# Swin layers, a bidirectional GRU and a routed mixture of experts

A Trainium2 kernel in raw Bass, and a series of changes to it. Each change is traced through the code, then its result is given.

The program runs Swin attention layers (`swin`), a normalisation pass (`prepare`), a GRU over both directions (`gru`) and a gated mixture of eight experts (`mixture`), each written as one instruction stream per engine and ordered by semaphores. In `mixture` a pair of 48-token tiles `u` in (0, 1) is one step, there are 33 steps, and `pairs` interleaves the 18 slots of `body` for step `n` with `front` for step `n + 1`. `front` mixes the GRU history, normalises it, computes router logits and top-rank weights, and PE transposes those weights so that ACT can keep them in `ct[par][u]` and, scaled by 4096 in fp16, in rows 0 to 15 of `cs[par][u]`; DVE writes the rounding remainder into rows 32 to 47. In `body` PE spreads one expert's weight over bank `W` with `sel16` and `cs`, ACT applies Gelu to `U[u]`, DVE multiplies the two into `hm[u]`, and PE accumulates the expert's output in `Y[u]`. Setup is published through `ready`: DVE increments it once after scaling `gw` and `mv` and twice while filling `sel16`.

## The inputs

The reference program's inputs, by name, type and shape:

~~~text
x: float32 [16, 1, 224, 224]
txt: float32 [16, 32, 64]
L0_tok_pe_w: float32 [64, 1, 4, 4]
L0_tok_pe_b: float32 [64]
L0_tok_pe_ng: float32 [64]
L0_tok_pe_nb: float32 [64]
L0_tok_n1g: float32 [2, 64]
L0_tok_n1b: float32 [2, 64]
L0_tok_qkv_w: float32 [2, 192, 64]
L0_tok_qkv_b: float32 [2, 192]
L0_tok_rpb: float32 [2, 169, 8]
L0_tok_proj_w: float32 [2, 64, 64]
L0_tok_proj_b: float32 [2, 64]
L0_tok_n2g: float32 [2, 64]
L0_tok_n2b: float32 [2, 64]
L0_tok_w1: float32 [2, 256, 64]
L0_tok_b1: float32 [2, 256]
L0_tok_w2: float32 [2, 64, 256]
L0_tok_b2: float32 [2, 64]
L0_attn_ln_g: float32 [64]
L0_attn_ln_b: float32 [64]
L0_attn_fwd_w_ih: float32 [192, 64]
L0_attn_fwd_w_hh: float32 [192, 64]
L0_attn_fwd_b_ih: float32 [192]
L0_attn_fwd_b_hh: float32 [192]
L0_attn_rev_w_ih: float32 [192, 64]
L0_attn_rev_w_hh: float32 [192, 64]
L0_attn_rev_b_ih: float32 [192]
L0_attn_rev_b_hh: float32 [192]
L0_attn_gate_w: float32 [64, 128]
L0_attn_gate_b: float32 [64]
L0_attn_out_w: float32 [64, 64]
L0_attn_out_b: float32 [64]
L0_ffn_router_w: float32 [8, 64]
L0_ffn_w1: float32 [8, 64, 64]
L0_ffn_b1: float32 [8, 64]
L0_ffn_w2: float32 [8, 64, 64]
L0_ffn_b2: float32 [8, 64]
~~~

## The kernel

This version passes the check below. Parts that the changes do not touch are left out, as marked.

~~~python
import concourse.bass as bass
from concourse import mybir
from contextlib import ExitStack
F32 = mybir.dt.float32
F16 = mybir.dt.float16
ACT = mybir.ActivationFunctionType
ALU = mybir.AluOpType
AX = mybir.AxisListType
NIMG, HB, C = 16, 8, 64
WS, GRID = 7, 56
SHIFT = WS // 2
NTOK = GRID * GRID
NTXT = 32
S = NTOK + NTXT
NW = GRID // WS
SC = WS * GRID
WT = WS * WS
NH, HD = 8, 8
KP = 64
EPS = 1e-5
LN_EXP = "natural_log_exp_and_others"
N1G, N1B, N2G, N2B, QB, KB, VB, PB, B2, B1 = range(10)
LV = 13
PEB, PEG, PENB = 2 * LV, 2 * LV + 1, 2 * LV + 2
NVEC = 2 * LV + 3
WQ, WK, WV, WP, W1, W2 = 0, 1, 2, 3, 4, 8
LW = 12
def swin(nc, patches, wts, pew, vec, rpb, amask, hmask, consts, tok1, tok2):
    with ExitStack() as ctx:
        def sb(name, shape, dt=F32):
            return ctx.enter_context(nc.sbuf_tensor(name, shape, dt))
        def bank(name):
            return ctx.enter_context(nc.psum_tensor(name, [128, 512], F32))
        def sem(name):
            return ctx.enter_context(nc.semaphore(name))
# ... lines 36 to 59 left out
        R, RP = 4, 6
# ... lines 61 to 68 left out
        G = [bank(f"G{u}") for u in (0, 1)]
        O = [bank(f"O{u}") for u in (0, 1)]
        P = [bank(f"P{u}") for u in (0, 1)]
        T = [bank(f"T{u}") for u in (0, 1)]
# ... lines 73 to 100 left out
        SUM_LAG, PROB_LAG, T_LAG, AV_LAG = 2, 3, 5, 6
        NS = 2 * 16
        def steps(eng, body, between=None):
            with eng.Fori(0, NW) as s:
                with eng.Fori(0, 4) as q:
# ... lines 106 to 139 left out
            def body(layer, s, q, wraps):
                n = layer * NS + s * 4 + q
                for u in (0, 1):
                    sp.wait_ge(x_free, n * 2 + u + 1)
                    src, dst = (patches, px[u]) if layer == 0 else (tok1, x[u])
                    for at, c0, c1 in ends(0, s, q, u, False) if layer == 0 else ends(1, s, q, u, wraps):
                        sp.dma_start(dst[:, c0:c1], src[:, bass.ds(at, c1 - c0)]).then_inc(loaded[u], 16)
                for u in (0, 1):
                    sp.wait_ge(x_free, n * 2 + u + 3)
                    out = tok1 if layer == 0 else tok2
                    for at, c0, c1 in ends(layer, s, q, u, wraps):
                        sp.dma_start(out[:, bass.ds(at, c1 - c0)], xo[u][:, c0:c1]).then_inc(stored[u], 16)
# ... lines 152 to 159 left out
        def _(pe):
# ... lines 161 to 174 left out
            def norm(k, m, wait_input):
# ... lines 176 to 178 left out
                for u in (0, 1):
                    pe.wait_ge(squared[k], m + u + 1)
                    mm(O[u][:, 0:SC], mean[:], sq[u][:], start=True, stop=True).then_inc(var_ready[k], 1)
            def body(layer, s, q, wraps):
                n = layer * NS + s * 4 + q
                m = n * 2
                W = lambda blk: w[:, layer, blk, :]
# ... lines 186 to 237 left out
                for u in (0, 1):
                    pe.wait_ge(normed["2"], m + u + 1)
                    for c in range(4):
                        if u == 1:
                            pe.wait_ge(gelu_done, m * 4 + c + 1)
                        mm((T + P)[c][:, 0:SC], W(W1 + c), xn[u][:, 0:SC], start=True, stop=True).then_inc(up_done, 1)
                for u in (0, 1):
                    pe.wait_ge(gelu_done, (m + u) * 4 + 4)
                    for c in range(4):
                        last = mm(O[u][:, 0:SC], W(W2 + c), gh[u][:, c, :], start=c == 0, stop=c == 3)
                    last.then_inc(down_done, 1)
            steps(pe, body)
        @block.scalar
        def _(act):
            A = nc.scalar.activation
            act.wait_ge(consts_ready, 1)
            def norm(k, m):
# ... lines 255 to 257 left out
                for u in (0, 1):
                    act.wait_ge(var_ready[k], m + u + 1)
                    A(lnv[u][:], O[u][:, 0:SC], ACT.Ln, bias=eps[:]).then_inc(log_ready[k], 1)
                    act.wait_ge(log_ready[k], m + u + 1)
                    A(rs[u][:], lnv[u][:], ACT.Exp, scale=-0.5).then_inc(rstd_ready[k], 1)
            def body(layer, s, q, wraps):
                n = layer * NS + s * 4 + q
                m = n * 2
                act.preload_act_table_set(LN_EXP)
                if layer == 0:
                    norm("p", m)
                norm("1", m)
                for u in (0, 1):
                    act.wait_ge(q_done, m + u + 1)
                    for h in (0, 1):
                        r = slice(64 * h, 64 * h + 64)
                        last = A(qbd[u][r, :, 64 * h:64 * h + WT], O[u][r, 0:SC].rearrange("p (w t) -> p w t", t=WT),
                                 ACT.Identity, bias=vf[r, layer, 0:1], scale=float(HD) ** -0.5)
                    last.then_inc(q_kept, 1)
                for u in (0, 1):
                    for b in (0, 1):
                        act.wait_ge(v_done, (m + u) * 2 + b + 1)
                        src = P[b][0:KP, :].rearrange("p (w h j e d) -> p w h j e d", w=4, h=2, j=4, e=2)
                        dst = vz[u][:, 4 * b:4 * b + 4].rearrange("p w (j s) -> p w j s", j=4)
                        for e in (0, 1):
                            r = slice(64 * e, 64 * e + 64)
                            for h in (0, 1):
                                c = 64 * h + HD * e
                                last = A(dst[r, :, :, c:c + HD], src[:, :, h, :, e, :], ACT.Copy)
                        last.then_inc(v_kept, 1)
                for i in range(16 + AV_LAG):
                    if i < 16:
                        act.wait_ge(shifted, m * 8 + i + 1)
                        A(ex[i % R][:], s2[i % R][:], ACT.Exp).then_inc(exps, 1)
                    if 0 <= i - T_LAG < 16:
                        j = i - T_LAG
                        act.wait_ge(transposed, m * 8 + j + 1)
                        A(pt[j % 2][:].rearrange("p a b -> p (a b)"), T[j % 2][:], ACT.Copy).then_inc(pt_kept, 1)
                    if i >= AV_LAG and (i - AV_LAG) % 4 == 3:
                        u, b = (i - AV_LAG) // 8, (i - AV_LAG) % 8 // 4
                        act.wait_ge(attended, (m + u) * 2 + b + 1)
                        for h in (0, 1):
                            r = slice(64 * h, 64 * h + 64)
                            last = A(ot[u][r, b * 4 * WT:(b + 1) * 4 * WT].rearrange("p (w t) -> p w t", t=WT),
                                     O[b][r, :].rearrange("p (w t) -> p w t", t=128)[:, :, 64 * h:64 * h + WT], ACT.Copy)
                        last.then_inc(o_kept, 1)
                for u in (0, 1):
                    act.wait_ge(projected, m + u + 1)
                    A(lnv[u][:], G[u][:, 0:SC], ACT.Identity, bias=vf[:, layer, 3:4]).then_inc(proj_biased, 1)
                norm("2", m)
                for u in (0, 1):
                    for c in range(4):
                        act.wait_ge(up_done, (m + u) * 4 + c + 1)
                        A(gh[u][:, c, :], (T + P)[c][:, 0:SC], ACT.Gelu, bias=vf[:, layer, 4 + c:5 + c]).then_inc(gelu_done, 1)
            steps(act, body)
        @block.gpsimd
        def _(pool):
            TT = nc.gpsimd.tensor_tensor
            def body(layer, s, q, wraps):
                n = layer * NS + s * 4 + q
                m = n * 2
                for i in range(16 + PROB_LAG):
                    if i < 16:
                        pool.wait_ge(max_ready, m * 8 + i + 1)
                        TT(s2[i % R][:], s1[i % R][:], mx[i % R][:].unsqueeze(2).broadcast_to([128, NH, WT]),
                           ALU.subtract).then_inc(shifted, 1)
                    if i >= PROB_LAG:
                        j = i - PROB_LAG
                        if j >= RP:
                            pool.wait_ge(transposed, m * 8 + j - RP + 1)
                        pool.wait_ge(rcp_ready, m * 8 + j + 1)
                        TT(pn[j % RP][:, :, 0:WT], ex[j % R][:], rc[j % R][:].unsqueeze(2).broadcast_to([128, NH, WT]),
                           ALU.mult).then_inc(probs, 1)
            pool.wait_ge(consts_ready, 1)
            steps(pool, body)
        @block.vector
        def _(dve):
            V = nc.vector
# ... lines 336 to 358 left out
            def body(layer, s, q, wraps):
# ... lines 360 to 362 left out
                if layer == 0:
                    for u in (0, 1):
                        dve.wait_ge(embedded, m + u + 1)
                        V.tensor_scalar(x[u][:], G[u][:, 0:SC], col(PEB), None, ALU.add).then_inc(emb_biased, 1)
                    for u in (0, 1):
                        dve.wait_ge(rstd_ready["p"], m + u + 1)
# ... lines 369 to 384 left out
                for i in range(16 + SUM_LAG):
# ... lines 386 to 393 left out
                    if i >= SUM_LAG:
                        j = i - SUM_LAG
                        dve.wait_ge(exps, m * 8 + j + 1)
                        V.tensor_reduce(sm[j % R][:], ex[j % R][:], AX.X, ALU.add).then_inc(sum_ready, 1)
                        dve.wait_ge(sum_ready, m * 8 + j + 1)
                        V.reciprocal(rc[j % R][:], sm[j % R][:]).then_inc(rcp_ready, 1)
                for u in (0, 1):
                    dve.wait_ge(proj_biased, m + u + 1)
# ... lines 402 to 407 left out
                for u in (0, 1):
                    dve.wait_ge(down_done, m + u + 1)
                    dve.wait_ge(stored[u], n * 32 + 1)
                    V.scalar_tensor_tensor(xo[u][:], O[u][:, 0:SC], col(layer * LV + B2), x[u][:],
# ... lines 412 to 419 left out
ROW = GRID * HB
HSCALE = 4096.0
WSCALE = 256.0
T16 = 16
NBLK = S // T16
def prepare(nc, consts, tok, txt, xparts, resid):
    Q = 4
    with ExitStack() as ctx:
        def sb(name, shape, dt=F32):
            return ctx.enter_context(nc.sbuf_tensor("b_" + name, shape, dt))
        def sem(name):
            return ctx.enter_context(nc.semaphore("b_" + name))
# ... lines 432 to 436 left out
        G = [ctx.enter_context(nc.psum_tensor(f"b_G{u}", [128, 512], F32)) for u in range(Q)]
        O = [ctx.enter_context(nc.psum_tensor(f"b_O{u}", [128, 512], F32)) for u in range(Q)]
# ... lines 439 to 448 left out
        def by_image(t, nt):
            return t[:, 0:HB * nt].rearrange("p (b t) -> p t b", t=nt)
# ... lines 451 to 453 left out
        def _(sp):
# ... lines 455 to 460 left out
            def store(tile, u, nt):
                sp.wait_ge(done, tile + 1)
                at = bass.ds(tile * ROW, HB * nt)
                for dst, t in ((xparts[0], xa[u]), (xparts[1], xb[u]), (resid, res[u])):
# ... lines 465 to 479 left out
        def _(pe):
            pe.wait_ge(consts_loaded, 32)
            def body(n, us, nt):
                m, w = n * Q, HB * nt
                for u in us:
                    pe.wait_ge(loaded[u], 16 * n + 16)
                    nc.tensor.matmul(G[u][:, 0:w], center[:], x[u][:, 0:w], start=True, stop=True).then_inc(centered, 1)
                for u in us:
                    pe.wait_ge(squared, m + u + 1)
                    nc.tensor.matmul(O[u][:, 0:w], mean[:], sq[u][:, 0:w], start=True, stop=True).then_inc(var_ready, 1)
            tiles(pe, body)
        @block.scalar
        def _(act):
            A = nc.scalar.activation
            act.wait_ge(ready, 1)
            act.preload_act_table_set(LN_EXP)
            def body(n, us, nt):
                m, w = n * Q, HB * nt
                for u in us:
                    act.wait_ge(centered, m + u + 1)
                    A(sq[u][:, 0:w], G[u][:, 0:w], ACT.Square).then_inc(squared, 1)
                for u in us:
                    act.wait_ge(var_ready, m + u + 1)
                    A(l1[u][:, 0:w], O[u][:, 0:w], ACT.Ln, bias=eps[:, 0:1])
                    A(l2[u][:, 0:w], O[u][:, 0:w], ACT.Ln, bias=eps[:, 1:2], scale=1.0 + EPS).then_inc(logs, 1)
                    act.wait_ge(logs, m + u + 1)
                    A(r1[u][:, 0:w], l1[u][:, 0:w], ACT.Exp, scale=-0.5)
                    A(r2[u][:, 0:w], l2[u][:, 0:w], ACT.Exp, scale=-0.5).then_inc(rstd, 1)
            tiles(act, body)
        @block.vector
        def _(dve):
            V = nc.vector
            V.memset(eps[:, 0:1], EPS)
            V.memset(eps[:, 1:2], EPS * EPS)
            for u in range(Q):
                V.memset(l1[u][:, 0:1], 0.0).then_inc(stored[u], 1)
            V.memset(res[0][:], 0.0).then_inc(ready, 1)
            dve.wait_ge(ready, 1)
            def body(n, us, nt):
                m = n * Q
                for u in us:
                    dve.wait_ge(rstd, m + u + 1)
                    dve.wait_ge(stored[u], n * 48 + 1)
                    c = by_image(G[u], nt)
                    V.scalar_tensor_tensor(by_token(xa[u], nt), c, HSCALE, by_image(r2[u], nt), ALU.mult, ALU.mult).then_inc(hi, 1)
                    V.scalar_tensor_tensor(by_token(xs[u], nt), c, HSCALE, by_image(r2[u], nt), ALU.mult, ALU.mult).then_inc(full, 1)
                    V.tensor_tensor(by_token(l1[u], nt), c, by_image(r1[u], nt), ALU.mult).then_inc(norm1, 1)
                    dve.wait_ge(full, m + u + 1)
                    V.tensor_tensor(xb[u][:, 0:HB * nt], xs[u][:, 0:HB * nt], xa[u][:, 0:HB * nt], ALU.subtract)
                    dve.wait_ge(norm1, m + u + 1)
                    V.tensor_tensor(by_token(res[u], nt), by_token(l1[u], nt), by_image(x[u], nt), ALU.add).then_inc(done, 1)
            tiles(dve, body)
def gru(nc, consts, wih, whh, gvec, xparts, hist):
    B, T = NIMG, T16
    with ExitStack() as ctx:
        def sb(name, shape, dt=F32):
            return ctx.enter_context(nc.sbuf_tensor("g_" + name, shape, dt))
        def sem(name):
            return ctx.enter_context(nc.semaphore("g_" + name))
# ... lines 539 to 558 left out
        RZ = [ctx.enter_context(nc.psum_tensor(f"g_RZ{u}", [128, 2, T, B], F32)) for u in (0, 1)]
        NX = [ctx.enter_context(nc.psum_tensor(f"g_NX{u}", [128, T, B, 2], F32)) for u in (0, 1)]
        BP = ctx.enter_context(nc.psum_tensor("g_BP", [128, 512], F32))
# ... lines 562 to 576 left out
        def _(sp):
            for dst, src in ((wi[:].rearrange("p a b c -> p (a b c)"), wih), (flat(wh[:]), whh), (vecs[:], gvec),
                             (ident[:], consts[0])):
                sp.dma_start(dst, src).then_inc(weights_loaded, 16)
            def load(k, u):
                for p in (0, 1):
                    sp.dma_start(flat(x[:, u, 0, p]), xparts[p][:, bass.ds(k * (T * HB), T * HB)]).then_inc(x_loaded[u], 16)
                    sp.dma_start(flat(x[:, u, 1, p]), xparts[p][:, bass.ds((NBLK - 1 - k) * (T * HB), T * HB)])\
                        .then_inc(x_loaded[u], 16)
            load(0, 0)
            load(1, 1)
            def body(i, first, last):
                for u in (0, 1):
                    k = i * 2 + u
                    sp.wait_ge(h_ready, (k + 1) * T)
                    sp.dma_start(hist[:, bass.ds(k * (T * B), T * B)], flat(h[:, u])).then_inc(h_stored, 16)
                    if not last:
                        load(k + 2, u)
            blocks(sp, body)
            sp.wait_ge(h_stored, 16 * NBLK)
        PROJ = [(g, d, half, w, p) for g in range(3) for d in (0, 1) for half in (0, 1)
                for w, p in ((wi1, 0), (wi2, 0), (wi1, 1))]
        @block.tensor
        def _(pe):
            def mm(dst, a, b, start=False):
                return nc.tensor.matmul(dst, a, b, start=start, stop=True, skip_group_check=True)
# ... lines 603 to 606 left out
            last.then_inc(bias_products, 1)
            pe.wait_ge(ready, 1)
            def set_biases(u):
                for bank, c in ((RZ[u], 0), (NX[u], 2)):
# ... lines 611 to 633 left out
            def body(i, first, last):
                for u in (0, 1):
                    k = i * 2 + u
                    more = not (last and u == 1)
                    for j in range(T):
                        s = k * T + j
                        if more and j == 0:
                            pe.wait_ge(x_loaded[1 - u], (i + 1 + u) * 64)
                            set_biases(1 - u)
                        if more and j > 0:
                            for q in range(3 * (j - 1), min(3 * j, len(PROJ))):
                                project(1 - u, q)
                        if more or j < T - 1:
                            to = (u, j + 1) if j < T - 1 else (1 - u, 0)
                            pe.wait_ge(zh1_ready, s + 1)
                            state(zh1, *to, low=False)
                            pe.wait_ge(zh2_ready, s + 1)
                            state(zh2, *to, low=True)
                            pe.wait_ge(zn1_ready, s + 1)
                            state(zn1, *to, low=False)
                            pe.wait_ge(zn2_ready, s + 1)
                            state(zn2, *to, low=True, last=True)
            blocks(pe, body)
        @block.scalar
        def _(act):
            unscale = 1.0 / (HSCALE * WSCALE)
            def body(i, first, last):
                for u in (0, 1):
                    for j in range(T):
                        s = (i * 2 + u) * T + j
                        act.wait_ge(gates_ready, s + 1)
                        nc.scalar.activation(rz[:, :, :, 1], RZ[u][:, :, j, :], ACT.Sigmoid, scale=unscale).then_inc(rz_ready, 1)
                        act.wait_ge(rz_ready, s + 1)
                        nc.scalar.activation(omz[:], rz[:, 1, :, 1], ACT.Identity, scale=-HSCALE, bias=one_s[:])
                        act.wait_ge(pre_n_ready, s + 1)
                        nc.scalar.activation(n_[:], pre_n[:, :, 1], ACT.Tanh, scale=unscale).then_inc(n_ready, 1)
            blocks(act, body)
        @block.vector
        def _(dve):
            V = nc.vector
# ... lines 674 to 699 left out
            for e, q in ((0, 3), (1, 2)):
                chain(V.tensor_scalar(side[:, :, e], side[:, :, e], bias[:, q:q + 1], None, ALU.add))
            chain(V.tensor_copy(bias1[:], bias_f[:]))
            V.tensor_tensor(bias2[:], bias_f[:], bias1[:], ALU.subtract).then_inc(ready, 1)
            def body(i, first, last):
                for u in (0, 1):
                    k = i * 2 + u
                    for j in range(T):
                        s = k * T + j
                        before = h[:, u, j - 1] if j else h[:, 1 - u, T - 1]
                        dve.wait_ge(rz_ready, s + 1)
                        dve.wait_ge(nh_ready, s + 1)
                        V.tensor_tensor_scan(pre_n[:].rearrange("p b e -> p (b e)"), rz[:, 0].rearrange("p b e -> p (b e)"),
                                             NX[u][:, j].rearrange("p b e -> p (b e)"), 0.0, ALU.mult, ALU.add)\
                            .then_inc(pre_n_ready, 1)
                        if not (first and s == 0):
                            dve.wait_ge(h_ready, s)
                        V.tensor_tensor(zh1[:], rz[:, 1, :, 1], before, ALU.mult).then_inc(zh1_ready, 1)
                        V.tensor_tensor(zh[:], rz[:, 1, :, 1], before, ALU.mult).then_inc(zh_ready, 1)
                        dve.wait_ge(zh_ready, s + 1)
                        V.tensor_tensor(zh2[:], zh[:], zh1[:], ALU.subtract).then_inc(zh2_ready, 1)
                        dve.wait_ge(n_ready, s + 1)
                        V.tensor_tensor(zn1[:], n_[:], omz[:], ALU.mult).then_inc(zn1_ready, 1)
                        V.tensor_tensor(zn[:], n_[:], omz[:], ALU.mult).then_inc(zn_ready, 1)
                        dve.wait_ge(zn_ready, s + 1)
                        V.tensor_tensor(zn2[:], zn[:], zn1[:], ALU.subtract).then_inc(zn2_ready, 1)
                        if j == 0 and not first:
                            dve.wait_ge(h_stored, 16 * (k - 1))
                        V.tensor_tensor(h[:, u, j], zn[:], zh[:], ALU.add).then_inc(h_ready, 1)
            blocks(dve, body)
NE = 8
TT = 48
TC = TT * HB
CH = TC // 128
MSTEP = S // TT // 2
MV_OB, MV_GB, MV_B1 = 0, 1, 2
def mixture(nc, consts, gru_w, out_w, router, wexp, b2w, sel_c, mvec, low_c, rank_c, hist, resid, out):
    with ExitStack() as ctx:
        def sb(name, shape, dt=F32):
            return ctx.enter_context(nc.sbuf_tensor("m_" + name, shape, dt))
        def sem(name):
            return ctx.enter_context(nc.semaphore("m_" + name))
        def bank(name):
            return ctx.enter_context(nc.psum_tensor("m_" + name, [128, 512], F32))
        two = lambda name, shape: [sb(f"{name}{u}", shape) for u in (0, 1)]
        ident, center, mean = sb("ident", [128, 128]), sb("center", [128, 128]), sb("mean", [128, 128])
        gw = sb("gw", [128, 3, C])
        ow, rw, we = sb("ow", [128, 128]), sb("rw", [128, 2 * NE]), sb("we", [128, NE, 2, 128])
        bw, sel = sb("bw", [2 * NE, 128]), sb("sel", [2 * NE, NE, 128])
        mv, low, rank_at = sb("mv", [128, 10]), sb("low", [128, NE, NE]), sb("rank_at", [128, NE])
        eps = sb("eps", [128, 1])
        fr, rev = two("fr", [128, TT, NIMG]), two("rev", [128, TT, NIMG])
        res, th, p = two("res", [128, TC]), two("th", [128, TC]), two("p", [128, TC])
        h2, sq, lnv, rs = (two(k, [128, TC]) for k in ("h2", "sq", "lnv", "rs"))
        xn, base = ([two(f"{k}{i}", [128, TC]) for i in (0, 1)] for k in ("xn", "base"))
        G6 = CH * 2
        lg, lx, lexp, rank, chosen, comb = (two(k, [128, G6, NE]) for k in ("lg", "lx", "lexp", "rank", "chosen", "comb"))
        beat = two("beat", [128, G6, NE, NE])
        rk2 = two("rk2", [128, G6, NE])
        lmx, lsum, lrc = (two(k, [128, G6]) for k in ("lmx", "lsum", "lrc"))
        ct = [two(f"ct{i}", [2 * NE, TC]) for i in (0, 1)]
        cs = [[sb(f"cs{i}{u}", [48, TC], F16) for u in (0, 1)] for i in (0, 1)]
        sel16 = sb("sel16", [48, NE, 128], F16)
        hg, hm = two("hg", [128, TC]), two("hm", [128, TC])
        y = two("y", [128, TC])
        A_, B_, L, W = (bank(k) for k in "ABLW")
        U, Y = ([bank(f"{k}{u}") for u in (0, 1)] for k in "UY")
        weights_loaded, scaled, ready = sem("weights_loaded"), sem("scaled"), sem("ready")
        loaded, stored = [sem("loaded0"), sem("loaded1")], [sem("stored0"), sem("stored1")]
        names = ("aligned gate_done tanh_done gated mixed summed centered squared var_ready log_ready rstd_ready normed "
                 "based routed logits_kept max_ready less_max beat_ready beat_upper ranks_a rank_ready lexp_ready chosen_ready "
                 "kept_exp sum_ready rcp_ready comb_ready comb_t comb_kept comb_split up_done spread gelu_done weighted down_done done").split()
        on = {k: sem(k) for k in names}
        block = ctx.enter_context(nc.Block())
        SLOTS, LATER = 2 * NE + 2, 6
        def pairs(eng, body, front):
            for i in range(SLOTS):
                front(0, 0, i)
            with eng.Fori(0, (MSTEP - 1) // 2) as k:
                for par in (0, 1):
                    n = 2 * k + par
                    body(n, par, lambda i: front(n + 1, 1 - par, i))
            body(MSTEP - 1, 0, lambda i: None)
        @block.sync
        def _(sp):
            flat = lambda t: t.rearrange("p a b -> p (a b)")
            for dst, src in ((ident[:], consts[0]), (center[:], consts[1]), (mean[:], consts[2]), (flat(gw[:]), gru_w),
                             (ow[:], out_w), (rw[:], router), (we[:].rearrange("p a b c -> p (a b c)"), wexp), (bw[:], b2w),
                             (flat(sel[:]), sel_c), (mv[:], mvec), (flat(low[:]), low_c), (rank_at[:], rank_c)):
                sp.dma_start(dst, src).then_inc(weights_loaded, 16)
            def load(t, u):
# ... lines 791 to 798 left out
            def store(n):
                for u in (0, 1):
                    t = n * 2 + u
                    sp.wait_ge(on["done"], t + 3)
                    sp.dma_start(out[:, bass.ds(t * TC, TC)], y[u][:]).then_inc(stored[u], 16)
            load(0, 0)
# ... lines 805 to 813 left out
        @block.gpsimd
        def _(pool):
            def front(n, par, i):
                for u in (0, 1):
                    if i - LATER * u == 5:
                        pool.wait_ge(on["normed"], n * 2 + u + 1)
                        nc.gpsimd.tensor_tensor(base[par][u][:], h2[u][:], xn[par][u][:], ALU.add).then_inc(on["based"], 1)
            def body(n, par, ahead):
                for i in range(SLOTS):
                    ahead(i)
            pairs(pool, body, front)
        @block.tensor
        def _(pe):
            def mm(dst, a, b, start=True, stop=True, **k):
                return nc.tensor.matmul(dst, a, b, start=start, stop=stop, **k)
            pe.wait_ge(ready, 3)
            def front(n, par, i):
                for u in (0, 1):
                    t, k = n * 2 + u, i - LATER * u
                    if k == 0:
                        pe.wait_ge(loaded[u], n * 48 + 48)
                        pe.wait_ge(on["aligned"], t + 1)
                        if not (isinstance(t, int) and t == 0):
                            pe.wait_ge(on["normed"], t)
                        for w, bk in ((0, A_), (1, B_)):
                            for half in (0, 1):
                                last = mm(bk[C * half:C * half + C, 0:TC], gw[:, w, :], fr[u][:, :, HB * half:HB * half + HB])
                        last.then_inc(on["gate_done"], 1)
                    if k == 1:
                        pe.wait_ge(on["gated"], t + 1)
                        for half in (0, 1):
                            mm(A_[C * half:C * half + C, 0:TC], gw[:, 2, :], fr[u][:, :, HB * half:HB * half + HB])
                        mm(A_[:, 0:TC], ow[:], p[u][:], start=False, skip_group_check=True).then_inc(on["mixed"], 1)
                    if k == 2:
                        pe.wait_ge(on["summed"], t + 1)
                        mm(B_[:, 0:TC], center[:], h2[u][:]).then_inc(on["centered"], 1)
                    if k == 3:
                        pe.wait_ge(on["squared"], t + 1)
                        mm(A_[:, 0:TC], mean[:], sq[u][:]).then_inc(on["var_ready"], 1)
                    if k == 5:
                        pe.wait_ge(on["normed"], t + 1)
                        if not (isinstance(t, int) and t == 0):
                            pe.wait_ge(on["comb_kept"], t)
                        for c in range(CH):
                            last = mm(L[:, 2 * NE * c:2 * NE * (c + 1)], xn[par][u][:, 128 * c:128 * (c + 1)], rw[:])
                        last.then_inc(on["routed"], 1)
                    if k == 10:
                        pe.wait_ge(on["comb_ready"], t + 1)
                        for c in range(CH):
                            last = nc.tensor.transpose(L[0:2 * NE, 128 * c:128 * (c + 1)],
                                                       comb[u][:, 2 * c:2 * c + 2, :].rearrange("p a b -> p (a b)"), ident[:])
                        last.then_inc(on["comb_t"], 1)
            def body(n, par, ahead):
                m = n * 2
                for i in range(SLOTS):
                    if i >= 2:
                        e, u = (i - 2) // 2, i % 2
                        pe.wait_ge(on["weighted"], m * NE + i - 2 + 1)
                        last = mm(Y[u][:, 0:TC], we[:, e, 1, :], hm[u][:], start=False, stop=e == NE - 1)
                        if e == NE - 1:
                            last.then_inc(on["down_done"], 1)
                    if i < 2 * NE:
                        e, u = i // 2, i % 2
                        mm(U[u][:, 0:TC], we[:, e, 0, :], xn[par][u][:]).then_inc(on["up_done"], 1)
                        if e == 0:
                            pe.wait_ge(on["comb_kept"], m + u + 1)
                            pe.wait_ge(on["done"], m + u + 1)
                            mm(Y[u][:, 0:TC], bw[:], ct[par][u][:], stop=False)
                        if i >= 1:
                            pe.wait_ge(on["weighted"], m * NE + i)
                        if e == 0:
                            pe.wait_ge(on["comb_split"], m + u + 1)
                        mm(W[:, 0:TC], sel16[:, e, :], cs[par][u][:]).then_inc(on["spread"], 1)
                    ahead(i)
            pairs(pe, body, front)
        @block.scalar
        def _(act):
            A = nc.scalar.activation
            act.wait_ge(ready, 3)
            def front(n, par, i):
                for u in (0, 1):
                    t, k = n * 2 + u, i - LATER * u
                    if k == 0:
                        act.wait_ge(loaded[u], n * 48 + 48)
                        A(fr[u][C:128], rev[u][C:128, ::-1, :], ACT.Copy).then_inc(on["aligned"], 1)
                    if k == 1:
                        act.wait_ge(on["gate_done"], t + 1)
                        A(th[u][:], A_[:, 0:TC], ACT.Tanh, scale=0.5, bias=mv[:, MV_GB:MV_GB + 1]).then_inc(on["tanh_done"], 1)
                    if k == 3:
                        act.wait_ge(on["centered"], t + 1)
                        A(sq[u][:], B_[:, 0:TC], ACT.Square).then_inc(on["squared"], 1)
                    if k == 4:
                        act.preload_act_table_set(LN_EXP)
                        act.wait_ge(on["var_ready"], t + 1)
                        A(lnv[u][:], A_[:, 0:TC], ACT.Ln, bias=eps[:]).then_inc(on["log_ready"], 1)
                        act.wait_ge(on["log_ready"], t + 1)
                        A(rs[u][:], lnv[u][:], ACT.Exp, scale=-0.5).then_inc(on["rstd_ready"], 1)
                    if k == 7:
                        act.wait_ge(on["less_max"], t + 1)
                        A(lexp[u][:], lx[u][:], ACT.Exp).then_inc(on["lexp_ready"], 1)
                    if k == 11:
                        act.wait_ge(on["comb_t"], t + 1)
                        A(ct[par][u][:], L[0:2 * NE, 0:TC], ACT.Copy)
                        A(cs[par][u][0:2 * NE], L[0:2 * NE, 0:TC], ACT.Copy, scale=HSCALE).then_inc(on["comb_kept"], 1)
            def body(n, par, ahead):
                for i in range(SLOTS):
                    ahead(i)
                    if i < 2 * NE:
                        e, u = i // 2, i % 2
                        act.wait_ge(on["up_done"], n * (2 * NE) + i + 1)
                        A(hg[u][:], U[u][:, 0:TC], ACT.Gelu, bias=mv[:, MV_B1 + e:MV_B1 + e + 1]).then_inc(on["gelu_done"], 1)
            pairs(act, body, front)
        @block.vector
        def _(dve):
            V = nc.vector
            dve.wait_ge(weights_loaded, 12 * 16)
            V.memset(eps[:], EPS).then_inc(stored[0], 1)
            V.memset(lmx[0][:], 0.0).then_inc(stored[1], 1)
            V.tensor_scalar(gw[:, 0, :], gw[:, 0, :], 1.0 / HSCALE, None, ALU.mult)
            V.tensor_scalar(gw[:, 1, :], gw[:, 1, :], 0.5 / HSCALE, None, ALU.mult)
            V.tensor_scalar(gw[:, 2, :], gw[:, 2, :], 1.0 / HSCALE, None, ALU.mult)
            V.tensor_scalar(mv[:, MV_GB:MV_GB + 1], mv[:, MV_GB:MV_GB + 1], 0.5, None, ALU.mult).then_inc(on["done"], 1)
            V.memset(hg[0][:, 0:1], 0.0).then_inc(on["done"], 1)
            dve.wait_ge(on["done"], 2)
            V.memset(hg[1][:, 0:1], 0.0).then_inc(ready, 1)
            dve.wait_ge(ready, 1)
            for t in (cs[0] + cs[1]):
                V.memset(t[:], 0.0)
            V.memset(sel16[:], 0.0).then_inc(scaled, 1)
            dve.wait_ge(scaled, 1)
            for r in (0, 32):
                V.tensor_scalar(sel16[r:r + 2 * NE], sel[:], 1.0 / HSCALE, None, ALU.mult).then_inc(ready, 1)
            bc = lambda t: t.unsqueeze(2).broadcast_to([128, G6, NE])
            def front(n, par, i):
                for u in (0, 1):
                    t, k = n * 2 + u, i - LATER * u
                    if k == 1:
                        dve.wait_ge(on["tanh_done"], t + 1)
                        V.scalar_tensor_tensor(p[u][:], th[u][:], 1.0, B_[:, 0:TC], ALU.add, ALU.mult).then_inc(on["gated"], 1)
                    if k == 2:
                        dve.wait_ge(on["mixed"], t + 1)
                        if not (isinstance(t, int) and t < 2):
                            dve.wait_ge(on["based"], t - 1)
                        V.scalar_tensor_tensor(h2[u][:], A_[:, 0:TC], mv[:, MV_OB:MV_OB + 1], res[u][:], ALU.add, ALU.add)\
                            .then_inc(on["summed"], 1)
                    if k == 4:
                        dve.wait_ge(on["rstd_ready"], t + 1)
                        V.tensor_tensor(xn[par][u][:], B_[:, 0:TC], rs[u][:], ALU.mult).then_inc(on["normed"], 1)
                    if k == 6:
                        dve.wait_ge(on["routed"], t + 1)
                        V.tensor_copy(lg[u][:].rearrange("p a b -> p (a b)"), L[:, 0:G6 * NE]).then_inc(on["logits_kept"], 1)
                        dve.wait_ge(on["logits_kept"], t + 1)
                        V.tensor_reduce(lmx[u][:], lg[u][:], AX.X, ALU.max).then_inc(on["max_ready"], 1)
                        dve.wait_ge(on["max_ready"], t + 1)
                        V.tensor_tensor(lx[u][:], lg[u][:], bc(lmx[u][:]), ALU.subtract).then_inc(on["less_max"], 1)
                    if k == 7:
                        V.tensor_tensor(beat[u][:], lg[u][:].unsqueeze(2).broadcast_to([128, G6, NE, NE]),
                                        lg[u][:].unsqueeze(3).broadcast_to([128, G6, NE, NE]), ALU.is_gt).then_inc(on["beat_ready"], 1)
                        dve.wait_ge(on["beat_ready"], t + 1)
                        V.tensor_tensor(beat[u][:], beat[u][:], low[:].unsqueeze(1).broadcast_to([128, G6, NE, NE]), ALU.mult)\
                            .then_inc(on["beat_upper"], 1)
                    if k == 8:
                        dve.wait_ge(on["beat_upper"], t + 1)
                        V.tensor_reduce(rank[u][:], beat[u][:], AX.X, ALU.add)
                        V.tensor_reduce(rk2[u][:], beat[u][:].rearrange("p g e j -> p g j e"), AX.X, ALU.add).then_inc(on["ranks_a"], 1)
                        dve.wait_ge(on["ranks_a"], t + 1)
                        V.tensor_tensor(rank[u][:], rank[u][:], rk2[u][:], ALU.subtract).then_inc(on["rank_ready"], 1)
                        dve.wait_ge(on["rank_ready"], t + 1)
                        V.tensor_tensor(chosen[u][:], rank[u][:], rank_at[:].unsqueeze(1).broadcast_to([128, G6, NE]), ALU.is_lt)\
                            .then_inc(on["chosen_ready"], 1)
                    if k == 9:
                        dve.wait_ge(on["lexp_ready"], t + 1)
                        dve.wait_ge(on["chosen_ready"], t + 1)
                        V.tensor_tensor(lexp[u][:], lexp[u][:], chosen[u][:], ALU.mult).then_inc(on["kept_exp"], 1)
                        dve.wait_ge(on["kept_exp"], t + 1)
                        V.tensor_reduce(lsum[u][:], lexp[u][:], AX.X, ALU.add).then_inc(on["sum_ready"], 1)
                        dve.wait_ge(on["sum_ready"], t + 1)
                        V.reciprocal(lrc[u][:], lsum[u][:]).then_inc(on["rcp_ready"], 1)
                        dve.wait_ge(on["rcp_ready"], t + 1)
                        V.tensor_tensor(comb[u][:], lexp[u][:], bc(lrc[u][:]), ALU.mult).then_inc(on["comb_ready"], 1)
                    if k == (12, 11)[u]:
                        dve.wait_ge(on["comb_kept"], t + 1)
                        V.scalar_tensor_tensor(cs[par][u][32:32 + 2 * NE], ct[par][u][:], HSCALE, cs[par][u][0:2 * NE],
                                               ALU.mult, ALU.subtract).then_inc(on["comb_split"], 1)
            def body(n, par, ahead):
                for i in range(SLOTS):
                    ahead(i)
                    if i < 2 * NE:
                        u = i % 2
                        dve.wait_ge(on["spread"], n * (2 * NE) + i + 1)
                        dve.wait_ge(on["gelu_done"], n * (2 * NE) + i + 1)
                        V.tensor_tensor(hm[u][:], hg[u][:], W[:, 0:TC], ALU.mult).then_inc(on["weighted"], 1)
                for u in (0, 1):
                    t = n * 2 + u
                    dve.wait_ge(on["down_done"], t + 1)
                    dve.wait_ge(on["based"], t + 1)
                    dve.wait_ge(stored[u], n * 16 + 1)
                    V.tensor_tensor(y[u][:], Y[u][:, 0:TC], base[par][u][:], ALU.add).then_inc(on["done"], 1)
            pairs(dve, body, front)
def _halves(a):
    return a.reshape((2, HB) + a.shape[1:])
# ... lines 1015 to 1022 left out
def swin_inputs(i):
# ... lines 1024 to 1037 left out
    at = np.arange(WT)
    rel = (at[:, None] // WS - at[None] // WS + WS - 1) * (2 * WS - 1) + at[:, None] % WS - at[None] % WS + WS - 1
    part = lambda at: np.where(at < WS - SHIFT, 0, 1)
    row, col = part(at // WS), part(at % WS)
    differ = [np.zeros((WT, WT), bool), col[:, None] != col[None], row[:, None] != row[None]]
    differ.append(differ[1] | differ[2])
    def rows(t):
# ... lines 1045 to 1047 left out
    rpb = np.concatenate([rows(i["L0_tok_rpb"][l][rel].transpose(0, 2, 1)) for l in range(2)], 1)
    amask = np.concatenate([rows(np.repeat(np.where(d, f(-100), f(0))[:, None], NH, 1)) for d in differ], 1)
    heads = _dup((np.arange(C)[:, None] // HD == np.arange(NH)[None]).astype(f))
    mean = _diag(np.full((C, C), 1.0 / C, f))
    consts = np.stack([np.eye(128, dtype=f), np.eye(128, dtype=f) - mean, mean])
# ... lines 1053 to 1085 left out
def program(nc, a, out):
    dram = lambda name, cols, dt=F32: nc.dram_tensor(name, (128, cols), dt, kind="Internal").ap()
# ... lines 1088 to 1095 left out
def kernel(**inputs):
# ... lines 1097 to 1103 left out
    aps = {k: nc.dram_tensor(k, v.shape, mybir.dt.from_np(v.dtype), kind="ExternalInput").ap() for k, v in arrays.items()}
    out = nc.dram_tensor("out", (128, HB * S), F32, kind="ExternalOutput").ap()
# ... lines 1106 to 1109 left out
~~~

## The check

Each version is built for the chip and then run in the instruction-level simulator with its race detector on. The run must end, and the outputs must be finite and agree with the reference within bounds. A version can fail by a data race (a PSUM bank conflict among them), a semaphore race, a deadlock, NaN or inf, wrong values, a read of memory that it has not written, or a refusal by the build. The simulator fills memory that was never written with NaN and refuses most reads of bytes that still belong to an earlier tile.

## Change 1, to the kernel above

~~~diff
--- before.py
+++ after.py
@@ -758,8 +758,6 @@
         rk2 = two("rk2", [128, G6, NE])
         lmx, lsum, lrc = (two(k, [128, G6]) for k in ("lmx", "lsum", "lrc"))
         ct = [two(f"ct{i}", [2 * NE, TC]) for i in (0, 1)]
-        cs = [[sb(f"cs{i}{u}", [48, TC], F16) for u in (0, 1)] for i in (0, 1)]
-        sel16 = sb("sel16", [48, NE, 128], F16)
         hg, hm = two("hg", [128, TC]), two("hm", [128, TC])
         y = two("y", [128, TC])
         A_, B_, L, W = (bank(k) for k in "ABLW")
@@ -768,7 +766,7 @@
         loaded, stored = [sem("loaded0"), sem("loaded1")], [sem("stored0"), sem("stored1")]
         names = ("aligned gate_done tanh_done gated mixed summed centered squared var_ready log_ready rstd_ready normed "
                  "based routed logits_kept max_ready less_max beat_ready beat_upper ranks_a rank_ready lexp_ready chosen_ready "
-                 "kept_exp sum_ready rcp_ready comb_ready comb_t comb_kept comb_split up_done spread gelu_done weighted down_done done").split()
+                 "kept_exp sum_ready rcp_ready comb_ready comb_t comb_kept up_done spread gelu_done weighted down_done done").split()
         on = {k: sem(k) for k in names}
         block = ctx.enter_context(nc.Block())
         SLOTS, LATER = 2 * NE + 2, 6
@@ -881,15 +879,13 @@
                             mm(Y[u][:, 0:TC], bw[:], ct[par][u][:], stop=False)
                         if i >= 1:
                             pe.wait_ge(on["weighted"], m * NE + i)
-                        if e == 0:
-                            pe.wait_ge(on["comb_split"], m + u + 1)
-                        mm(W[:, 0:TC], sel16[:, e, :], cs[par][u][:]).then_inc(on["spread"], 1)
+                        mm(W[:, 0:TC], sel[:, e, :], ct[par][u][:]).then_inc(on["spread"], 1)
                     ahead(i)
             pairs(pe, body, front)
         @block.scalar
         def _(act):
             A = nc.scalar.activation
-            act.wait_ge(ready, 3)
+            act.wait_ge(ready, 1)
             def front(n, par, i):
                 for u in (0, 1):
                     t, k = n * 2 + u, i - LATER * u
@@ -913,8 +909,7 @@
                         A(lexp[u][:], lx[u][:], ACT.Exp).then_inc(on["lexp_ready"], 1)
                     if k == 11:
                         act.wait_ge(on["comb_t"], t + 1)
-                        A(ct[par][u][:], L[0:2 * NE, 0:TC], ACT.Copy)
-                        A(cs[par][u][0:2 * NE], L[0:2 * NE, 0:TC], ACT.Copy, scale=HSCALE).then_inc(on["comb_kept"], 1)
+                        A(ct[par][u][:], L[0:2 * NE, 0:TC], ACT.Copy).then_inc(on["comb_kept"], 1)
             def body(n, par, ahead):
                 for i in range(SLOTS):
                     ahead(i)
@@ -937,12 +932,6 @@
             dve.wait_ge(on["done"], 2)
             V.memset(hg[1][:, 0:1], 0.0).then_inc(ready, 1)
             dve.wait_ge(ready, 1)
-            for t in (cs[0] + cs[1]):
-                V.memset(t[:], 0.0)
-            V.memset(sel16[:], 0.0).then_inc(scaled, 1)
-            dve.wait_ge(scaled, 1)
-            for r in (0, 32):
-                V.tensor_scalar(sel16[r:r + 2 * NE], sel[:], 1.0 / HSCALE, None, ALU.mult).then_inc(ready, 1)
             bc = lambda t: t.unsqueeze(2).broadcast_to([128, G6, NE])
             def front(n, par, i):
                 for u in (0, 1):
@@ -991,10 +980,6 @@
                         V.reciprocal(lrc[u][:], lsum[u][:]).then_inc(on["rcp_ready"], 1)
                         dve.wait_ge(on["rcp_ready"], t + 1)
                         V.tensor_tensor(comb[u][:], lexp[u][:], bc(lrc[u][:]), ALU.mult).then_inc(on["comb_ready"], 1)
-                    if k == (12, 11)[u]:
-                        dve.wait_ge(on["comb_kept"], t + 1)
-                        V.scalar_tensor_tensor(cs[par][u][32:32 + 2 * NE], ct[par][u][:], HSCALE, cs[par][u][0:2 * NE],
-                                               ALU.mult, ALU.subtract).then_inc(on["comb_split"], 1)
             def body(n, par, ahead):
                 for i in range(SLOTS):
                     ahead(i)
~~~

The change removes the fp16 pair `cs` and `sel16`, their setup and `comb_split`, feeds the `W` matmul from `sel` and `ct`, and lowers ACT's `ready` wait to 1. Two things are to be checked: whether `ct[par][u]` is complete under `comb_kept` when the `W` matmul reads it, and whether the remaining increments of `ready` reach every value that an engine of `mixture` waits for.

`A(ct[par][u][:], L[0:2 * NE, 0:TC], ACT.Copy)` now carries the `comb_kept` increment itself and writes all 16 rows by 384 columns of `ct[par][u]`. At `e == 0` PE makes `pe.wait_ge(on["comb_kept"], m + u + 1)` ahead of the `Y` matmul, and the `W` matmul on the same `ct[par][u]` stands behind that wait, as do those of every later `e`. The first place holds.

`ready` has three printed increments in the kernel above: one on `V.memset(hg[1][:, 0:1], 0.0)` and one for each `r` in `(0, 32)` of the `sel16` loop. The diff deletes the loop, so one increment remains. DVE and ACT wait for 1 and pass. PE's line is outside the diff and still reads `pe.wait_ge(ready, 3)`.

PE therefore stands at 1 of 3 before its first matmul. ACT makes its `aligned` copy and then waits at `k == 1` for `gate_done` from PE; DVE waits for `tanh_done` from ACT; Pool waits for `normed` from DVE. No engine has an increment of `ready` left, so all stay where they are.

Verdict: it deadlocks.

Result: the version deadlocked.

~~~text
DeadlockException: Deadlock detected!
simulate(): machine quiescent with 31 timeline(s) still parked — deadlock:
  core 0 I-8207: parked on SemWait { wait: SyncWait { sync_type: semaphore, id: 205, ant_name: Some("m_summed"), wait_mode: sem_ge_imm, wait_value: Some(1), wait_reg: None }, receive_overhead_ns: 0 }
  core 0 I-8308: parked on SemWait { wait: SyncWait { sync_type: semaphore, id: 211, ant_name: Some("m_normed"), wait_mode: sem_ge_imm, wait_value: Some(1), wait_reg: None }, receive_overhead_ns: 35 }
  core 0 I-8310: parked on DeviceAcquire { device: Engine { engine: Pool, component: WAIT_STAGE }, role: OTHER, parts: DeviceParts { mask: 65535, mode: 0 } }
  core 0 I-8312: parked on DeviceAcquire { device: Engine { engine: Pool, component: WAIT_STAGE }, role: OTHER, parts: DeviceParts { mask: 65535, mode: 0 } }
[cut]
~~~

## Change 2, to the kernel above

~~~diff
--- before.py
+++ after.py
@@ -826,7 +826,7 @@
         def _(pe):
             def mm(dst, a, b, start=True, stop=True, **k):
                 return nc.tensor.matmul(dst, a, b, start=start, stop=stop, **k)
-            pe.wait_ge(ready, 3)
+            pe.wait_ge(ready, 1)
             def front(n, par, i):
                 for u in (0, 1):
                     t, k = n * 2 + u, i - LATER * u
@@ -903,8 +903,8 @@
                         act.wait_ge(on["centered"], t + 1)
                         A(sq[u][:], B_[:, 0:TC], ACT.Square).then_inc(on["squared"], 1)
                     if k == 4:
+                        act.wait_ge(on["var_ready"], t + 1)
                         act.preload_act_table_set(LN_EXP)
-                        act.wait_ge(on["var_ready"], t + 1)
                         A(lnv[u][:], A_[:, 0:TC], ACT.Ln, bias=eps[:]).then_inc(on["log_ready"], 1)
                         act.wait_ge(on["log_ready"], t + 1)
                         A(rs[u][:], lnv[u][:], ACT.Exp, scale=-0.5).then_inc(on["rstd_ready"], 1)
~~~

The change lowers PE's opening wait on `ready` from 3 to 1 and moves ACT's preload of `LN_EXP` behind its wait on `var_ready`. Two things are to be checked: whether the set `LN_EXP` is active when the `Ln` into `lnv[u]` runs, and whether both writes of `sel16` are ordered before PE's first `W` matmul by a wait that PE still makes.

After the change ACT's stream at `k == 4` reads: the wait on `var_ready`, `act.preload_act_table_set(LN_EXP)`, the `Ln` into `lnv[u]`, the wait on `log_ready`, the `Exp`. No activation stands between the preload and the `Ln`, and a semaphore wait selects no table. The set is `natural_log_exp_and_others`, which the Trainium skill's page "ScalarE: Activation LUTs" lists with both exp and ln. The `Ln` still comes after the wait, so `A_` is ready too. The first place holds.

`ready` reaches 1 on the memset of `hg[1]`, which follows the scaling of `gw`, and 3 only when both `sel16` scalings have completed. PE now passes at 1, but its first matmul, at `k == 0` of `front(0, 0, 0)`, stands behind `pe.wait_ge(on["aligned"], t + 1)`. ACT increments `aligned` only after its own `act.wait_ge(ready, 3)`, which the diff leaves alone.

Both writes of `sel16` are therefore complete before any PE matmul. The first `W` matmul comes later still, in `body`, and also waits for `comb_split`, which DVE raises after its setup.

Verdict: it passes the check.

Result: the version passed the check.

## Change 3, to the kernel above

~~~diff
--- before.py
+++ after.py
@@ -991,10 +991,6 @@
                         V.reciprocal(lrc[u][:], lsum[u][:]).then_inc(on["rcp_ready"], 1)
                         dve.wait_ge(on["rcp_ready"], t + 1)
                         V.tensor_tensor(comb[u][:], lexp[u][:], bc(lrc[u][:]), ALU.mult).then_inc(on["comb_ready"], 1)
-                    if k == (12, 11)[u]:
-                        dve.wait_ge(on["comb_kept"], t + 1)
-                        V.scalar_tensor_tensor(cs[par][u][32:32 + 2 * NE], ct[par][u][:], HSCALE, cs[par][u][0:2 * NE],
-                                               ALU.mult, ALU.subtract).then_inc(on["comb_split"], 1)
             def body(n, par, ahead):
                 for i in range(SLOTS):
                     ahead(i)
~~~

The change deletes from DVE's `front` the step that writes rows 32 to 47 of `cs[par][u]` and increments `comb_split`. Two things are to be checked: whether rows 32 to 47 of `cs[par][u]` hold what the `W` matmul needs for its bounds, and whether PE's wait on `comb_split` at `e == 0` has an increment that satisfies it.

Setup fills all four `cs` tiles with 0.0, and ACT writes only `cs[par][u][0:2 * NE]`. The deleted step was the one printed writer of rows 32 to 47 after that memset. Those rows now stay 0.0: finite, but without the remainder of ACT's fp16 rounding, so the `W` product would carry weights of fp16 precision alone. That fault lies behind the second place, because no `W` matmul is reached.

`comb_split` had one printed increment, on the deleted `V.scalar_tensor_tensor`. PE's `body(0, ...)` at `i == 0` issues the `U` matmul, passes `comb_kept` at 1 and `done` (2 from setup), issues the `Y` matmul, and then meets `pe.wait_ge(on["comb_split"], m + u + 1)`: 0 against 1.

DVE, at the same slot, waits for `spread` to be 1, which only that `W` matmul increments. ACT finishes its first Gelu and then waits in `front` at `k == 1` for `gate_done` to be 3; PE's gate matmul for that tile is in `ahead(0)`, behind the stuck wait. Pool waits for `normed` to be 3, from DVE. Every engine waits on PE, and PE on a count that nothing raises.

Verdict: it deadlocks.

Result: the version deadlocked.

~~~text
DeadlockException: Deadlock detected!
simulate(): machine quiescent with 9 timeline(s) still parked — deadlock:
  The program has branches, so an instruction said to be still to come may never run.
  Core 0: PE is stuck at I-8409 (Matmult, kernel.py:828): m_comb_split (Sem229) is 0 and must be >= 1. Nothing found on this core adds to it.
  Core 0: PL is stuck at I-8325 (TensorTensor, kernel.py:820): m_normed (Sem211) is 2 and must be >= 3. DVE I-9279 (TensorTensor, kernel.py:961) would add 1, but comes 15 instructions after I-9248, where DVE is stuck; 3 more instructions would add to it.
  Core 0: DVE is stuck at I-9248 (EventSemaphore, just before kernel.py:1001): m_spread (Sem231) is 0 and must be >= 1. PE I-8409 (Matmult, kernel.py:828) would add 1, but PE is stuck at it; 47 more instructions would add to it.
[cut]
~~~
